# A change to a kernel

A Trainium2 kernel in Tile for eight cores. Each change is traced through the code before it is run; then its result is given, and at the end why.

## The reference

~~~python
import numpy as np
import jax
import jax.numpy as jnp
def _softmax(x, axis=-1):
    return jax.nn.softmax(x, axis=axis)
def _gelu(x):
    return jax.nn.gelu(x, approximate=True)
def _silu(x):
    return jax.nn.silu(x)
def _sigmoid(x):
    return jax.nn.sigmoid(x)
def _layernorm(x, axis=-1, eps=1e-05):
    m = jnp.mean(x, axis=axis, keepdims=True)
    v = jnp.var(x, axis=axis, keepdims=True)
    return (x - m) / jnp.sqrt(v + eps)
def _scatter_add(tgt, idx, src, axis=0):
    return tgt.at[idx].add(src)
def _segment_sum(src, seg, n):
    return jax.ops.segment_sum(src, seg, n)
kernel_name = 'mk_xattn_ffn_d1_seqx_r4_336b1c'
def setup_float32(seed: int=0):
    np.random.seed(seed)
    _w = jnp.asarray
    def _rec_inputs():
        import jax
        import jax.numpy as jnp
        _rk = jax.random.key(0)
        x = -0.0002928 + 1 * jax.random.normal(jax.random.fold_in(_rk, 1), (8, 256, 256), jnp.float32)
        _lenS = 256 - jax.random.randint(jax.random.fold_in(_rk, 7), (8,), 0, max(1, 256 // 4) + 1, jnp.int32)
        _lenS2 = 256 - jax.random.randint(jax.random.fold_in(_rk, 8), (8,), 0, max(1, 256 // 4) + 1, jnp.int32)
        _ctx_1024P = jax.random.normal(jax.random.fold_in(_rk, 11), (8, 16, 256), jnp.float32)
        _ctx_1024c = jax.random.dirichlet(jax.random.fold_in(_rk, 511), 0.3 * jnp.ones((16,), jnp.float32), (8, 256))
        _ctx_1024t = jnp.einsum('bsk,bkd->bsd', _ctx_1024c, _ctx_1024P)
        _ctx_1024t = _ctx_1024t * jax.lax.rsqrt(jnp.mean(jnp.square(_ctx_1024t)) + 1e-12) * 0.953939
        ctx_1024 = -1.39393e-06 + 0.999914 * (_ctx_1024t + 0.3 * jax.random.normal(jax.random.fold_in(_rk, 611), (8, 256, 256), jnp.float32))
        return (x, ctx_1024)
    x, ctx_1024 = _rec_inputs()
    def _L0_xattn_setup():
        import jax, jax.numpy as jnp
        import numpy as np
        E_PHI = 256
        E_F = 256
        HID = 256
        N_HEADS = 16
        HEAD_DIM = HID // N_HEADS
        key = jax.random.key(0)
        ks = jax.random.split(key, 9)
        B, S = (2, 512)
        s = 0.02
        return {'q': jax.random.normal(ks[0], (B, S, E_PHI), jnp.float32), 'k': jax.random.normal(ks[1], (B, S, E_PHI), jnp.float32), 'v': jax.random.normal(ks[2], (B, S, E_F), jnp.float32), 'W_q': jax.random.normal(ks[3], (E_PHI, HID), jnp.float32) * s, 'W_k': jax.random.normal(ks[4], (E_PHI, HID), jnp.float32) * s, 'W_v': jax.random.normal(ks[5], (E_F, HID), jnp.float32) * s, 'b_v': jax.random.normal(ks[6], (HID,), jnp.float32) * s, 'W_o': jax.random.normal(ks[7], (HID, E_F), jnp.float32) * s, 'b_o': jax.random.normal(ks[8], (E_F,), jnp.float32) * s}
    _L0_xattn_all = _L0_xattn_setup()
    _L0_xattn_in = {k: v for k, v in _L0_xattn_all.items() if k in ('W_q', 'W_k', 'W_v', 'b_v', 'W_o', 'b_o')}
    del _L0_xattn_all
    def _L0_ffn_setup():
        import jax, jax.numpy as jnp
        import numpy as np
        E = 8
        K = 2
        CAP_FACTOR = 1.0
        key = jax.random.key(0)
        k0, k1, k2, k3 = jax.random.split(key, 4)
        B, S, M, H = (4, 512, 256, 1024)
        x = jax.random.normal(k0, (B, S, M), jnp.float32)
        wg = jax.random.normal(k1, (M, E), jnp.float32) * 0.02
        w1 = jax.random.normal(k2, (E, M, H), jnp.float32) * 0.02
        b1 = jnp.zeros((E, H), jnp.float32)
        w2 = jax.random.normal(k3, (E, H, M), jnp.float32) * 0.02
        b2 = jnp.zeros((E, M), jnp.float32)
        return {'x': x, 'wg': wg, 'w1': w1, 'b1': b1, 'w2': w2, 'b2': b2}
    _L0_ffn_all = _L0_ffn_setup()
    _L0_ffn_in = {k: v for k, v in _L0_ffn_all.items() if k in ('wg', 'w1', 'b1', 'w2', 'b2')}
    del _L0_ffn_all
    return {'x': x, 'ctx_1024': ctx_1024, 'L0_xattn_W_q': _L0_xattn_in['W_q'], 'L0_xattn_W_k': _L0_xattn_in['W_k'], 'L0_xattn_W_v': _L0_xattn_in['W_v'], 'L0_xattn_b_v': _L0_xattn_in['b_v'], 'L0_xattn_W_o': _L0_xattn_in['W_o'], 'L0_xattn_b_o': _L0_xattn_in['b_o'], 'L0_ffn_wg': _L0_ffn_in['wg'], 'L0_ffn_w1': _L0_ffn_in['w1'], 'L0_ffn_b1': _L0_ffn_in['b1'], 'L0_ffn_w2': _L0_ffn_in['w2'], 'L0_ffn_b2': _L0_ffn_in['b2']}
def reference_float32(x, ctx_1024, L0_xattn_W_q, L0_xattn_W_k, L0_xattn_W_v, L0_xattn_b_v, L0_xattn_W_o, L0_xattn_b_o, L0_ffn_wg, L0_ffn_w1, L0_ffn_b1, L0_ffn_w2, L0_ffn_b2):
    import jax
    import jax.numpy as jnp
    def _L0_xattn_ref(q, k, v, W_q, W_k, W_v, b_v, W_o, b_o):
        import jax, jax.numpy as jnp
        import numpy as np
        E_PHI = 256
        E_F = 256
        HID = 256
        N_HEADS = 16
        HEAD_DIM = HID // N_HEADS
        B, S, _ = q.shape
        qh = (q @ W_q).reshape(B, S, N_HEADS, HEAD_DIM)
        kh = (k @ W_k).reshape(B, S, N_HEADS, HEAD_DIM)
        vh = (v @ W_v + b_v).reshape(B, S, N_HEADS, HEAD_DIM)
        scale = 1.0 / jnp.sqrt(jnp.float32(HEAD_DIM))
        scores = jnp.einsum('bihd,bjhd->bhij', qh, kh) * scale
        i = jnp.arange(S)[:, None]
        j = jnp.arange(S)[None, :]
        keep = (j < i) | (i == 0) & (j == 0)
        scores = jnp.where(keep, scores, jnp.float32(-jnp.inf))
        probs = jax.nn.softmax(scores, axis=-1)
        attn = jnp.einsum('bhij,bjhd->bihd', probs, vh).reshape(B, S, HID)
        return attn @ W_o + b_o
    def _L0_ffn_ref(x, wg, w1, b1, w2, b2):
        import jax, jax.numpy as jnp
        import numpy as np
        E = 8
        K = 2
        CAP_FACTOR = 1.0
        B, S, M = x.shape
        N = B * S
        capacity = int(CAP_FACTOR * K * N // E)
        xt = x.reshape(N, M)
        logits = xt @ wg
        scores = jax.nn.softmax(logits, axis=-1)
        topv, topi = jax.lax.top_k(scores, K)
        topv = topv / jnp.sum(topv, axis=-1, keepdims=True)
        masks = jax.nn.one_hot(topi.T, E, dtype=jnp.int32)
        flat = masks.reshape(K * N, E)
        locs = jnp.cumsum(flat, axis=0) - 1
        pos = jnp.sum(locs * flat, axis=-1).reshape(K, N).T
        valid = pos < capacity
        gate = topv * valid.astype(topv.dtype)
        pos_c = jnp.where(valid, pos, 0)
        xk = xt[:, None, :] * valid[..., None].astype(xt.dtype)
        disp = jnp.zeros((E, capacity, M), xt.dtype)
        disp = disp.at[topi, pos_c].add(xk)
        h = jax.nn.relu(jnp.einsum('ecm,emh->ech', disp, w1) + b1[:, None, :])
        y = jnp.einsum('ech,ehm->ecm', h, w2) + b2[:, None, :]
        out = jnp.sum(gate[..., None] * y[topi, pos_c], axis=1)
        return out.reshape(B, S, M)
    x = x + _L0_xattn_ref(_layernorm(x, axis=-1), ctx_1024, ctx_1024, L0_xattn_W_q, L0_xattn_W_k, L0_xattn_W_v, L0_xattn_b_v, L0_xattn_W_o, L0_xattn_b_o)
    x = x + _L0_ffn_ref(_layernorm(x, axis=-1), L0_ffn_wg, L0_ffn_w1, L0_ffn_b1, L0_ffn_w2, L0_ffn_b2)
    return x
_drawn_inputs = setup_float32
def setup_float32(seed=0):
    import zlib
    import numpy as np
    out = dict(_drawn_inputs(seed))
    spreads = {'L0_ffn_b1': (0.0, 0.1), 'L0_ffn_b2': (0.0, 0.1)}
    factors = {'L0_xattn_W_q': 7.937, 'L0_xattn_W_k': 7.055, 'L0_xattn_b_v': 4.772}
    for name, (base, spread) in spreads.items():
        noise = np.random.default_rng([zlib.crc32(name.encode()), seed]).standard_normal(out[name].shape)
        drawn = base * np.exp(spread * noise) if base else spread * noise
        out[name] = jnp.asarray(drawn.astype(out[name].dtype))
    for name, factor in factors.items():
        out[name] = (out[name] * factor).astype(out[name].dtype)
    return out
def setup_inputs():
    return {k: jnp.asarray(v).astype(jnp.bfloat16) for k, v in setup_float32(0).items()}
def reference(**inputs):
    out = reference_float32(**{k: v.astype(jnp.float32) for k, v in inputs.items()})
    return jax.tree.map(lambda v: v.astype(jnp.bfloat16), out)
~~~

## The kernel

This version passes the check below. Lines that stand in the diff are not repeated here, as marked.

~~~python
import contextlib
import numpy as np
import ml_dtypes
import concourse.bass as bass
from concourse import mybir
BF = mybir.dt.bfloat16
F32 = mybir.dt.float32
I32 = mybir.dt.int32
U32 = mybir.dt.uint32
ET = mybir.EngineType
ALU = mybir.AluOpType
ACT = mybir.ActivationFunctionType
AX = mybir.AxisListType
R8 = ("core_a", "core_b", "hbm")
NEG = -1.0e30
C_ID, C_ON, C_KR, A_END = 0, 128, 256, 258
C_N0, C_N1, C_T0, C_T1, M_END = 0, 128, 256, 384, 512
C_US, C_IO, C_E8, C_END = 0, 128, 640, 648
def input_shard_spec():
    return {"x": (R8, None, None), "ctx_1024": (R8, None, None)}
def _tables():
    p = np.arange(128)[:, None]
    f = np.arange(128)[None, :]
    a = np.zeros((128, A_END), np.float32)
    a[:, C_ID:C_ID + 128] = p == f
    a[:, C_KR] = -(p[:, 0] % 32 == 16).astype(np.float32)
    a[:, C_ON:C_ON + 128] = 1.0
    m = np.zeros((128, M_END), np.float32)
    c = np.zeros((128, C_END), np.float32)
    strict = np.where(f < p, 0.0, NEG)
    first = strict.copy()
    first[0, 0] = 0.0
    m[:, C_N0:C_N0 + 128] = first
    m[:, C_N1:C_N1 + 128] = strict
    m[:, C_T0:C_T0 + 128] = first.T
    m[:, C_T1:C_T1 + 128] = strict.T
    c[:, C_US:C_US + 128] = p < f
    c[:, C_IO:C_IO + 512] = np.arange(512)[None, :] - 256.0
    c[:, C_E8:C_E8 + 8] = np.arange(8)[None, :]
    rank = np.zeros((8, 128, 8), np.float32)
    for r in range(8):
        rank[r, :, :r] = 1.0
    bf = ml_dtypes.bfloat16
    return a.astype(bf), m.astype(bf), c.astype(bf), rank
def kernel(tc, ins, outs):
    nc = tc.nc
    out = outs[0]
    V, S, G, T = nc.vector, nc.scalar, nc.gpsimd, nc.tensor
    atab, mtab, ctab, rtab = _tables()
    atab = nc.inline_tensor(atab, "atab")
    mtab = nc.inline_tensor(mtab, "mtab")
    ctab = nc.inline_tensor(ctab, "ctab")
    rtab = nc.inline_tensor(rtab, "rtab")
    with contextlib.ExitStack() as es:
        cp = es.enter_context(tc.tile_pool(name="consts", bufs=1))
# ... lines 56 to 63 stand in the diff
            return ps.tile(list(shape), dt, tag="e", bufs=2, name=name)
        def one(name, shape=(128, 512), dt=F32):
            return ps.tile(list(shape), dt, tag="q", bufs=2, name=name)
        S.preload_act_table_set("natural_log_exp_and_others")
        x_sb = ap.tile([128, 2, 256], BF, name="x_sb")
        c_sb = ap.tile([128, 2, 256], BF, name="c_sb")
        cta = cp.tile([128, A_END], BF, name="cta")
        mt = cp.tile([128, M_END], BF, name="mt")
        ct = cp.tile([128, C_END], BF, name="ct")
        wraw = {n: wp.tile([128, 2, 256], BF, name="w" + n) for n in "qkvo"}
        ld = lambda n: ins["L0_xattn_W_" + n][:, :].rearrange("(k p) f -> p k f", p=128)
# ... lines 75 to 81 stand in the diff
        nc.sync.dma_start(out=cta[:], in_=atab[:, :])
        nc.sync.dma_start(out=wraw["q"][:], in_=ld("q"))
        nc.sync.dma_start(out=wraw["k"][:], in_=ld("k"))
        nc.sync.dma_start(out=mt[:], in_=mtab[:, :])
        nc.sync.dma_start(out=wraw["v"][:], in_=ld("v"))
# ... lines 87 to 96 stand in the diff
            b = wp.tile([128, 8, 256], BF, name=f"w2_{e}")
            nc.sync.dma_start(out=a[:], in_=ins["L0_ffn_w1"][e].rearrange("(k p) h -> p k h", p=128))
            nc.sync.dma_start(out=b[:], in_=ins["L0_ffn_w2"][e].rearrange("(k p) h -> p k h", p=128))
            w1.append(a)
            w2.append(b)
        pid = nc.sync.partition_id()
        nc.sync.dma_start(out=rt[:], in_=rtab[bass.ds(pid, 1), :, :].rearrange("o p r -> (o p) r"))
        ident = cta[:, C_ID:C_ID + 128]
        ones = cta[:, C_ON:C_ON + 128]
        ustrict = ct[:, C_US:C_US + 128]
        zz = cp.tile([128, 512], BF, name="zz")
        wqp = wp.tile([128, 2, 16, 32], BF, name="wqp")
        wkp = wp.tile([128, 2, 16, 32], BF, name="wkp")
        krow = cp.tile([128, 1], F32, name="krow")
        eps = cp.tile([128, 1], F32, name="eps")
        mpad = ap.tile([128, 2, 16, 32], BF, name="mpad")
        va = ap.tile([128, 2, 16, 17], BF, name="va")
        xn = ap.tile([128, 2, 256], BF, name="xn")
        cT = ap.tile([128, 2, 256], BF, name="cT")
        xT = ap.tile([128, 2, 256], BF, name="xT")
        kb = ap.tile([128, 4, 256], BF, name="kb")
        qb = ap.tile([128, 4, 256], BF, name="qb")
# ... lines 119 to 129 stand in the diff
        rden = ap.tile([128, 2, 16], F32, name="rden")
# ... lines 131 to 142 stand in the diff
            return mt[:, c:c + 128].unsqueeze(1).to_broadcast([128, 4, 128])
        def transp_t(w, src, t):
            for k in range(2):
                T.transpose(w[:, k, :], src[:, t, k * 128:(k + 1) * 128], ident)
# ... lines 147 to 152 stand in the diff
        dummy(5)
        mv1 = tp.tile([128, 2, 2], F32, name="mv1")
        for t in range(2):
            st = tp.tile([128, 6], F32, name=f"st1{t}", tag="st")
            V.bn_stats(out=st[:], in_=x_sb[:, t, :])
            V.bn_aggr(out=mv1[:, t, :], in_=st[:])
        rs1 = tp.tile([128, 2], F32, name="rs1")
        S.activation(out=rs1[:], in_=mv1[:, :, 1], func=ACT.Ln, bias=eps[:])
        S.activation(out=rs1[:], in_=rs1[:], func=ACT.Exp, scale=-0.5)
        cps_ = [ex(f"tpc{t}", (128, 2, 128), BF) for t in range(2)]
        for t in range(2):
            transp_t(cps_[t], c_sb, t)
        dummy(2)
        vcopy(cT[:, :, 0:128], cps_[0][:])
        scopy(cT[:, :, 128:256], cps_[1][:])
        V.tensor_copy(out=krow[:], in_=cta[:, C_KR:C_KR + 1])
        for t in range(2):
            V.tensor_scalar(out=xn[:, t, :], in0=x_sb[:, t, :], scalar1=mv1[:, t, 0:1], scalar2=rs1[:, t:t + 1], op0=ALU.subtract, op1=ALU.mult)
        V.tensor_scalar(out=wqp[:, :, :, 0:16], in0=wraw["q"][:].rearrange("p k (h c) -> p k h c", c=16), scalar1=0.25, scalar2=None, op0=ALU.mult)
        V.tensor_copy(out=wkp[:, :, :, 0:16], in_=wraw["k"][:].rearrange("p k (h c) -> p k h c", c=16))
        xps_ = [ex(f"tpx{t}", (128, 2, 128), BF) for t in range(2)]
        for t in range(2):
            transp_t(xps_[t], xn, t)
            (scopy if t else vcopy)(xT[:, :, t * 128:(t + 1) * 128], xps_[t][:])
        qps = [one(f"qps{i}", (128, 2, 256)) for i in range(2)]
        kps = [big(f"kps{i}") for i in range(2)]
        for q in range(4):
            for k in range(2):
                T.matmul(kps[q // 2][:, (q % 2) * 256:(q % 2 + 1) * 256], lhsT=wkp[:, k, 4 * q:4 * q + 4, :].rearrange("p h c -> p (h c)"), rhs=cT[:, k, :], start=(k == 0), stop=(k == 1))
        for q in range(4):
            for k in range(2):
                T.matmul(qps[q // 2][:, q % 2, :], lhsT=wqp[:, k, 4 * q:4 * q + 4, :].rearrange("p h c -> p (h c)"), rhs=xT[:, k, :], start=(k == 0 and q % 2 == 0), stop=(k == 1), skip_group_check=True)
        for hf in range(2):
            S.activation(out=kb[:, 2 * hf:2 * hf + 2, :].rearrange("p q t -> p (q t)"), in_=kps[hf][:], func=ACT.Identity, bias=krow[:])
        V.tensor_copy(out=qb[:, 0:2, :], in_=qps[0][:])
        S.copy(out=qb[:, 2:4, :], in_=qps[1][:])
        def vproj():
            vps = ex("vps", (128, 2, 256))
            for t in range(2):
                T.matmul(vps[:, t], lhsT=ones[0:1, :], rhs=brow[:, 0, :], start=True, stop=False)
                for k in range(2):
                    T.matmul(vps[:, t], lhsT=cT[:, k, t * 128:(t + 1) * 128], rhs=wraw["v"][:, k, :], start=False, stop=(k == 1))
            S.copy(out=va[:, :, :, 0:16], in_=vps[:].rearrange("p t (h c) -> p t h c", c=16))
        def pair(tiles, lhs, rhs, jp, mask):
            for q in range(4):
                for j2 in range(2):
                    P = slice(64 * jp + 32 * j2, 64 * jp + 32 * j2 + 32)
                    T.matmul(tiles[j2][:, q * 128:(q + 1) * 128], lhsT=lhs(P, q), rhs=rhs(P, q), start=(q == 0 or mask is None), stop=(mask is None), skip_group_check=True)
            if mask is not None:
                for j2 in range(2):
                    T.matmul(tiles[j2][:], lhsT=ident, rhs=mask4(mask), start=False, stop=True, skip_group_check=True)
            return [w[:].rearrange("p (q i) -> p q i", q=4) for w in tiles]
        def sunit(nm, t, jt, jp, mask):
            return pair([big(f"{nm}{jp}{j2}") for j2 in range(2)], lambda P, q: qb[P, q, t * 128:(t + 1) * 128], lambda P, q: kb[P, q, jt * 128:(jt + 1) * 128], jp, mask)
        def tunit(blk, kt, t, jp, mask, al):
            us = pair([al(f"t{blk}{jp}{j2}") for j2 in range(2)], lambda P, q: kb[P, q, kt * 128:(kt + 1) * 128], lambda P, q: qb2[P, q, t * 128:(t + 1) * 128], jp, mask)
            for j2 in range(2):
                S.activation(out=pT[:, blk].rearrange("p (q j) i -> p j q i", j=4)[:, 2 * jp + j2], in_=us[j2], func=ACT.Exp)
        mx4 = mpad[:].rearrange("p t (q j) c -> p t j q c", j=4)
        def addmax(t, jp, eng):
            P = slice(64 * jp, 64 * jp + 64)
            for q in range(4):
                T.matmul(qps[q // 2][P, q % 2, t * 128:(t + 1) * 128], lhsT=mpad[:, t, 4 * q + 2 * jp:4 * q + 2 * jp + 2, :].rearrange("p h c -> p (h c)"), rhs=ident, start=False, stop=True, skip_group_check=True)
            for i in range(2):
                eng(qb2[P, 2 * i:2 * i + 2, t * 128:(t + 1) * 128], qps[i][P, :, t * 128:(t + 1) * 128])
        def rmax(dst, u):
            V.tensor_reduce(out=dst, in_=u, axis=AX.X, op=ALU.max)
        def s0(jp):
            return sunit("s0_", 0, 0, jp, C_N0)
        def s1(jt, jp):
            return sunit(f"s1{jt}_", 1, jt, jp, C_N1 if jt else None)
        def max0(jp, us):
            for j2 in range(2):
                rmax(mx4[:, 0, 2 * jp + j2, :, 16], us[j2])
        def max1(jt, jp, us):
            for j2 in range(2):
                rmax(mtmp[:, jp, jt, j2], us[j2])
        def both1(jp):
            V.tensor_tensor(out=mx4[:, 1, 2 * jp:2 * jp + 2, :, 16], in0=mtmp[:, jp, 0], in1=mtmp[:, jp, 1], op=ALU.max)
        def t0(jp, al):
            tunit(0, 0, 0, jp, C_T0, al)
        def t1(jp, al):
            tunit(1, 0, 1, jp, None, al)
        def t2(jp, al):
            tunit(2, 1, 1, jp, C_T1, al)
        def small_setup():
            wsum = big("wsum", (128, 8))
            for k in range(2):
                T.matmul(wsum[:], lhsT=ones, rhs=wg[:, k, :], start=(k == 0), stop=(k == 1))
# ... lines 242 to 250 stand in the diff
        u = s0(0)
        max0(0, u)
        vproj()
        u = s1(1, 0)
        max1(1, 0, u)
        both1(0)
        addmax(0, 0, scopy)
        u = s0(1)
        max0(1, u)
        t0(0, ex)
        addmax(1, 0, scopy)
        u = s1(0, 1)
        max1(0, 1, u)
        t1(0, ex)
        u = s1(1, 1)
        max1(1, 1, u)
        both1(1)
        addmax(0, 1, scopy)
        t2(0, ex)
        t0(1, big)
        addmax(1, 1, vcopy)
# ... lines 272 to 288 stand in the diff
            V.tensor_tensor(out=at[:, t].rearrange("p (h c) -> p h c", c=16), in0=av4[:, :, 0:16], in1=rden[:, t, :].unsqueeze(2).to_broadcast([128, 16, 16]), op=ALU.mult)
        def attT(t):
            w = ex(f"tpa{t}", (128, 2, 128), BF)
# ... lines 292 to 318 stand in the diff
            V.bn_stats(out=st[:], in_=ow[t][:, 0])
# ... lines 320 to 343 stand in the diff
        cum = ap.tile([128, 2, 2, 8], BF, name="cum")
        idf = ap.tile([128, 2, 2], F32, name="idf")
# ... lines 346 to 400 stand in the diff
        with tc.collective(replica_groups=[list(range(8))], shared_outs=[call[:]], sems=1) as cc:
            (recv,) = cc.sems
            inc = cc.remote_dma_broadcast_einops(call[:], cnt[:], remote_sem=recv, repeat="R p f -> S p R f")
            cc.wait_inc(recv, inc, acquire=[call[:]])
        df = ap.tile([128, 2], F32, name="df")
        rr = ap.tile([128, 2, 2], F32, name="rr")
        g1 = ap.tile([128, 2, 2], F32, name="g1")
        prod = ap.tile([128, 2, 2, 2, 8], F32, name="prod")
        ro = ap.tile([128, 2, 8], F32, name="ro")
        slot = ap.tile([128, 2, 2, 2], F32, name="slot")
        cw = ap.tile([128, 8, 16], F32, name="cw")
        gk = ap.tile([128, 2, 2], F32, name="gk")
        gm = ap.tile([128, 2, 2, 512], BF, name="gm")
        gte = ap.tile([128, 2, 8], BF, name="gte")
        gTe = ap.tile([8, 2, 128], BF, name="gTe")
        G.tensor_tensor(out=df[:], in0=mx[:, :, 1], in1=mx[:, :, 0], op=ALU.subtract)
        G.tensor_tensor(out=df[:], in0=df[:], in1=rs2[:], op=ALU.mult)
        G.tensor_tensor(out=ro[:], in0=lsel[:], in1=offc[:, 0:8].unsqueeze(1).to_broadcast([128, 2, 8]), op=ALU.add)
        G.tensor_tensor(out=prod[:, 0], in0=msk[:], in1=ro[:].unsqueeze(1).to_broadcast([128, 2, 2, 8]), op=ALU.mult)
        def addtree(z, n):
            while n > 1:
                n //= 2
                G.tensor_tensor(out=z(0, n), in0=z(0, n), in1=z(n, 2 * n), op=ALU.add)
        addtree(lambda a, b: prod[:, 0, :, :, a:b], 8)
        G.tensor_tensor(out=cw[:], in0=call[:], in1=rt[:].unsqueeze(2).to_broadcast([128, 8, 16]), op=ALU.mult)
        G.tensor_tensor(out=cw[:, :, 8:16], in0=cw[:, :, 8:16], in1=call[:, :, 0:8], op=ALU.add)
        addtree(lambda a, b: cw[:, a:b], 8)
        G.tensor_tensor(out=prod[:, 1], in0=lp[:], in1=cw[:, 0].rearrange("p (k e) -> p k e", k=2).unsqueeze(2).to_broadcast([128, 2, 2, 8]), op=ALU.add)
        G.tensor_tensor(out=prod[:, 1], in0=prod[:, 1], in1=msk[:], op=ALU.mult)
        addtree(lambda a, b: prod[:, 1, :, :, a:b], 8)
        G.tensor_scalar(out=gk[:], in0=prod[:, 1, :, :, 0], scalar1=512.0, scalar2=None, op0=ALU.is_lt)
        def gates():
            S.activation(out=rr[:, 1, :], in_=df[:], func=ACT.Exp)
            V.tensor_scalar(out=rr[:, 0, :], in0=rr[:, 1, :], scalar1=1.0, scalar2=None, op0=ALU.add)
            V.reciprocal(out=g1[:, 0, :], in_=rr[:, 0, :])
            V.tensor_tensor(out=g1[:, 1, :], in0=g1[:, 0, :], in1=rr[:, 1, :], op=ALU.mult)
            G.tensor_tensor(out=gk[:], in0=gk[:], in1=g1[:], op=ALU.mult)
            G.tensor_tensor(out=prod[:, 1], in0=msk[:], in1=gk[:].unsqueeze(3).to_broadcast([128, 2, 2, 8]), op=ALU.mult)
            G.tensor_tensor(out=gte[:], in0=prod[:, 1, 0], in1=prod[:, 1, 1], op=ALU.add)
        def gmat(t, k):
            V.tensor_scalar(out=gm[:, t, k, :], in0=ct[:, C_IO:C_IO + 512], scalar1=prod[:, 0, k, t, 0:1], scalar2=gk[:, k, t:t + 1], op0=ALU.is_equal, op1=ALU.mult)
            if k:
# ... lines 443 to 449 stand in the diff
            d = bank(f"d{e}", "d", 2)
# ... lines 451 to 479 stand in the diff
            for st in range(4):
                T.transpose(gp[:, st, t * 128:(t + 1) * 128], gm[:, t, 0, st * 128:(st + 1) * 128], ident)
        dispatch(0)
# ... lines 483 to 490 stand in the diff
            if e + 3 < 8:
                dispatch(e + 3)
            if e + 5 < 8:
                onehot(e + 5)
            if e == 1:
                gates()
            if 3 <= e < 7:
                gmat((e - 3) // 2, (e - 3) % 2)
            if e + 1 < 8:
                layer1(e + 1)
            layer2(e)
        gp = bank("gp", "d", 2, (128, 4, 256), BF)
        gtrans(0)
        gtrans(1)
        vcopy(gT[:], gp[:])
        gtp = bank("gtp", "h", 4, (8, 2, 128), BF)
        for t in range(2):
            T.transpose(gtp[:, t, :], gte[:, t, :], ident)
        scopy(gTe[:], gtp[:])
        ysl = ap.tile([128, 4, 256], BF, name="ysl")
        for st in range(4):
            yp = bank(f"yp{st}", "h", 4, (128, 256), BF)
            for m in range(2):
                T.transpose(yp[:, m * 128:(m + 1) * 128], yT[:, m, st * 128:(st + 1) * 128], ident)
            (scopy if st % 2 else vcopy)(ysl[:, st], yp[:])
        fin = [ap.tile([128, 256], BF, name=f"fin{t}") for t in range(2)]
        every = [ap.tile([128, 8, 256], BF, name=f"every{t}") for t in range(2)]
        for t in range(2):
            comb = bank(f"comb{t}", "d", 2, (128, 256))
            T.matmul(comb[:], lhsT=gTe[:, t, :], rhs=b2sb[:], start=True, stop=False)
            for st in range(4):
                T.matmul(comb[:], lhsT=gT[:, st, t * 128:(t + 1) * 128], rhs=ysl[:, st], start=False, stop=(st == 3))
            V.tensor_tensor(out=fin[t][:], in0=comb[:], in1=acc[:, t], op=ALU.add)
        sched.__exit__(None, None, None)
        with tc.collective(replica_groups=[list(range(8))], shared_outs=[every[0][:], every[1][:]], sems=2) as cc:
            incs = [cc.remote_dma_broadcast_einops(every[t][:], fin[t][:], remote_sem=cc.sems[t], repeat="R p f -> S p R f") for t in range(2)]
            for t in range(2):
                cc.wait_inc(cc.sems[t], incs[t], acquire=[every[t][:]])
        for t in range(2):
            for h in range(2):
                (nc.sync if h else nc.scalar).dma_start(out=out[4 * h:4 * h + 4, t * 128:(t + 1) * 128, :].rearrange("r p d -> p r d"), in_=every[t][:, 4 * h:4 * h + 4])
~~~

## The check

Each version is built for the chip and then run in the instruction-level simulator with its race detector on. The run must end, and the outputs must be finite and agree with the reference within bounds. A version can fail by a data race, a semaphore race, a deadlock, NaN or inf, wrong values, a read of memory that it has not written, or a refusal by the build. The simulator fills memory that was never written with NaN and refuses most reads of bytes that still belong to an earlier tile. Tile gives a tile its slot at its first write; tiles of one tag take their slots in the order in which the code first writes them, while other ready work may be reordered; a deadlock over slots is found when the kernel is built.

## Change 1, to the kernel above

~~~diff
--- before.py
+++ after.py
@@ -56,8 +56,7 @@
         wp = es.enter_context(tc.tile_pool(name="weights", bufs=1))
         ap = es.enter_context(tc.tile_pool(name="acts", bufs=1))
         tp = es.enter_context(tc.tile_pool(name="tmp", bufs=2))
-        ps1 = contextlib.ExitStack()
-        ps = ps1.enter_context(tc.tile_pool(name="ps", bufs=1, space=bass.MemoryType.PSUM))
+        ps = es.enter_context(tc.tile_pool(name="ps", bufs=1, space=bass.MemoryType.PSUM))
         def big(name, shape=(128, 512), dt=F32):
             return ps.tile(list(shape), dt, tag="w", bufs=4, name=name)
         def ex(name, shape=(128, 512), dt=F32):
@@ -75,7 +74,8 @@
         rt = cp.tile([128, 8], F32, name="rt")
         brow = cp.tile([1, 2, 256], BF, name="brow")
         wg = wp.tile([128, 2, 8], BF, name="wg")
-        b1raw = cp.tile([64, 128], BF, name="b1raw")
+        b1p = cp.tile([128, 128], BF, name="b1p")
+        boT = cp.tile([128, 2], BF, name="boT")
         b2sb = cp.tile([8, 256], BF, name="b2sb")
         nc.sync.dma_start(out=x_sb[:], in_=ins["x"][0].rearrange("(a p) d -> p a d", p=128))
         nc.scalar.dma_start(out=c_sb[:], in_=ins["ctx_1024"][0].rearrange("(a p) d -> p a d", p=128))
@@ -87,10 +87,11 @@
         nc.sync.dma_start(out=brow[:, 0, :], in_=ins["L0_xattn_b_v"][:].unsqueeze(0))
         nc.sync.dma_start(out=brow[:, 1, :], in_=ins["L0_xattn_b_o"][:].unsqueeze(0))
         nc.sync.dma_start(out=wg[:], in_=ins["L0_ffn_wg"][:, :].rearrange("(k p) e -> p k e", p=128))
-        nc.sync.dma_start(out=b1raw[:], in_=ins["L0_ffn_b1"][:, :].rearrange("e (t p) -> (e t) p", p=128))
         nc.sync.dma_start(out=wraw["o"][:], in_=ld("o"))
+        nc.sync.dma_start(out=boT[:], in_=ins["L0_xattn_b_o"][:].rearrange("(k p) -> p k", p=128))
         nc.sync.dma_start(out=ct[:], in_=ctab[:, :])
         nc.sync.dma_start(out=b2sb[:], in_=ins["L0_ffn_b2"][:, :])
+        nc.sync.dma_start(out=b1p[0:64, :], in_=ins["L0_ffn_b1"][:, :].rearrange("e (t p) -> (e t) p", p=128))
         w1, w2 = [], []
         for e in range(8):
             a = wp.tile([128, 2, 1024], BF, name=f"w1_{e}")
@@ -119,11 +120,13 @@
         qb2 = ap.tile([128, 4, 256], BF, name="qb2")
         pT = ap.tile([128, 3, 16, 128], BF, name="pT")
         mtmp = ap.tile([128, 2, 2, 2, 4], F32, name="mtmp")
-        b1T = cp.tile([128, 64], F32, name="b1T")
+        crow = cp.tile([1, 16], F32, name="crow")
+        xrT = ap.tile([128, 2, 256], BF, name="xrT")
+        woT = wp.tile([128, 2, 256], BF, name="woT")
+        wgo = wp.tile([128, 2, 2, 8], BF, name="wgo")
         wgc = wp.tile([128, 2, 8], F32, name="wgc")
         wgh = wp.tile([128, 2, 2, 8], BF, name="wgh")
         acc = ap.tile([128, 2, 256], F32, name="acc")
-        accT = ap.tile([128, 2, 256], BF, name="accT")
         x2 = ap.tile([128, 2, 256], BF, name="x2")
         at = ap.tile([128, 2, 256], BF, name="at")
         aT = ap.tile([128, 2, 256], BF, name="aT")
@@ -131,12 +134,16 @@
         mx = ap.tile([128, 2, 8], F32, name="mx")
         idx = ap.tile([128, 2, 8], U32, name="idx")
         rs2 = ap.tile([128, 2], F32, name="rs2")
+        nmr = ap.tile([128, 2], F32, name="nmr")
         V.memset(zz[:], 0.0)
         V.memset(wqp[:], 0.0)
         V.memset(eps[:], 1e-5)
         G.memset(wkp[:], 0.0)
         G.memset(mpad[:], 0.0)
         G.memset(va[:, :, :, 16:17], 1.0)
+        G.memset(b1p[64:128, :], 0.0)
+        G.memset(crow[:, 0:8], 1.0)
+        G.memset(crow[:, 8:16], 0.0)
         vcopy = lambda o, i: V.tensor_copy(out=o, in_=i)
         scopy = lambda o, i: S.copy(out=o, in_=i)
         def mask4(c):
@@ -147,6 +154,12 @@
         sched = tc.manual_schedule(engines={ET.PE, ET.DVE, ET.Activation})
         sched.__enter__()
         warm = big("warm")
+        creg = {}
+        for eng, et in ((T, ET.PE), (S, ET.Activation), (V, ET.DVE)):
+            for v in (1, 2, 256):
+                r = nc.alloc_register(et, f"c{v}_{et.name}")
+                eng.reg_mov(r, v)
+                creg[et, v] = r
         def dummy(n, cols=512):
             for i in range(n):
                 T.matmul(warm[:, 0:cols], lhsT=zz[:, 0:128], rhs=zz[:, 0:cols], start=True, stop=True)
@@ -242,9 +255,6 @@
             V.scalar_tensor_tensor(out=wgc[:], in0=wsum[:].unsqueeze(1).to_broadcast([128, 2, 8]), scalar=-1.0 / 256, in1=wg[:], op0=ALU.mult, op1=ALU.add)
             V.tensor_copy(out=wgh[:, 0], in_=wgc[:])
             V.tensor_tensor(out=wgh[:, 1], in0=wgc[:], in1=wgh[:, 0], op=ALU.subtract)
-            bp = big("bp", (128, 64), BF)
-            T.transpose(bp[:], b1raw[:], ident[0:64, 0:64])
-            V.tensor_copy(out=b1T[:], in_=bp[:])
         small_setup()
         u = s1(0, 0)
         max1(0, 0, u)
@@ -272,17 +282,45 @@
         t1(1, big)
         t2(1, ex)
         avp = {}
+        xrp = one("xrp", (128, 2, 256), BF)
+        wop = one("wop", (128, 2, 256), BF)
+        for t in range(2):
+            for k in range(2):
+                T.transpose(xrp[:, k, t * 128:(t + 1) * 128], x_sb[:, t, k * 128:(k + 1) * 128], ident)
+        vcopy(xrT[:], xrp[:])
+        for t in range(2):
+            for k in range(2):
+                T.transpose(wop[:, k, t * 128:(t + 1) * 128], wraw["o"][:, t, k * 128:(k + 1) * 128], ident)
+        vcopy(woT[:], wop[:])
+        for t in range(2):
+            avp[t] = one(f"avp{t}")
+        lps = [avp[t][:, 304:312] for t in range(2)]
+        wgp = avp[0][:, 288:304].rearrange("p (k e) -> p k e", k=2)
+        def dummy2(n):
+            for i in range(n):
+                T.matmul(avp[1][:, 320:512], lhsT=zz[:, 0:128], rhs=zz[:, 0:192], start=True, stop=True, skip_group_check=True)
+        for k in range(2):
+            for i in range(4):
+                kd, hl = i % 2, i // 2
+                T.matmul(wgp[:, k], lhsT=woT[:, kd, k * 128:(k + 1) * 128], rhs=wgh[:, hl, kd, :], start=(i == 0), stop=(i == 3), skip_group_check=True)
+        V.tensor_copy(out=wgo[:, 0], in_=wgp)
+        V.tensor_tensor(out=wgo[:, 1], in0=wgp, in1=wgo[:, 0], op=ALU.subtract)
+        for t in range(2):
+            for i in range(4):
+                kd, hl = i % 2, i // 2
+                T.matmul(lps[t], lhsT=xrT[:, kd, t * 128:(t + 1) * 128], rhs=wgh[:, hl, kd, :], start=(i == 0), stop=False, skip_group_check=True)
+                T.matmul(lps[t], lhsT=boT[:, kd:kd + 1].to_broadcast([128, 128]), rhs=wgh[:, hl, kd, :], start=False, stop=False, skip_group_check=True)
         def av(t):
-            a = avp[t] = one(f"avp{t}")
+            a = avp[t]
             for j in range(4):
                 for q in range(4):
                     h = 4 * q + j
                     o = a[:, h * 17:h * 17 + 17]
                     if t == 0:
-                        T.matmul(o, lhsT=pT[:, 0, h, :], rhs=va[:, 0, h, :], start=True, stop=True)
+                        T.matmul(o, lhsT=pT[:, 0, h, :], rhs=va[:, 0, h, :], start=True, stop=True, skip_group_check=True)
                     else:
-                        T.matmul(o, lhsT=pT[:, 1, h, :], rhs=va[:, 0, h, :], start=True, stop=False)
-                        T.matmul(o, lhsT=pT[:, 2, h, :], rhs=va[:, 1, h, :], start=False, stop=True)
+                        T.matmul(o, lhsT=pT[:, 1, h, :], rhs=va[:, 0, h, :], start=True, stop=False, skip_group_check=True)
+                        T.matmul(o, lhsT=pT[:, 2, h, :], rhs=va[:, 1, h, :], start=False, stop=True, skip_group_check=True)
         def norm(t):
             av4 = avp[t][:, 0:272].rearrange("p (h c) -> p h c", c=17)
             V.reciprocal(out=rden[:, t, :], in_=av4[:, :, 16])
@@ -292,27 +330,19 @@
             transp_t(w, at, t)
             scopy(aT[:, :, t * 128:(t + 1) * 128], w[:])
         ow = {}
-        def oproj(t):
-            ts_ = slice(t * 128, (t + 1) * 128)
+        def oproj0(t):
             w = ow[t] = big(f"ow{t}", (128, 2, 256))
-            ot = ex(f"ot{t}", (128, 2, 128))
-            for m in range(2):
-                T.matmul(ot[:, m], lhsT=x_sb[:, t, m * 128:(m + 1) * 128], rhs=ident, start=True, stop=False)
-                T.matmul(ot[:, m], lhsT=brow[:, 1, m * 128:(m + 1) * 128], rhs=ones[0:1, :], start=False, stop=False)
-                for k in range(2):
-                    T.matmul(ot[:, m], lhsT=wraw["o"][:, k, m * 128:(m + 1) * 128], rhs=aT[:, k, ts_], start=False, stop=(k == 1))
-            scopy(accT[:, :, ts_], ot[:])
             T.matmul(w[:, 0], lhsT=ident, rhs=x_sb[:, t], start=True, stop=False)
             T.matmul(w[:, 0], lhsT=ones[0:1, :], rhs=brow[:, 1, :], start=False, stop=False)
-            for k in range(2):
-                T.matmul(w[:, 0], lhsT=aT[:, k, ts_], rhs=wraw["o"][:, k, :], start=False, stop=(k == 1))
+        def oproj(t):
+            for k in range(2):
+                T.matmul(ow[t][:, 0], lhsT=aT[:, k, t * 128:(t + 1) * 128], rhs=wraw["o"][:, k, :], start=False, stop=(k == 1))
         def logits(t):
-            lps = one(f"lps{t}", (128, 8))
             for i in range(4):
                 k, hl = i % 2, i // 2
-                T.matmul(lps[:], lhsT=accT[:, k, t * 128:(t + 1) * 128], rhs=wgh[:, hl, k, :], start=(i == 0), stop=(i == 3))
-            V.max(out=mx[:, t, :], in_=lps[:])
-            V.max_index(out=idx[:, t, :], in_max=mx[:, t, :], in_values=lps[:])
+                T.matmul(lps[t], lhsT=aT[:, k, t * 128:(t + 1) * 128], rhs=wgo[:, hl, k, :], start=False, stop=(i == 3), skip_group_check=True)
+            V.max(out=mx[:, t, :], in_=lps[t])
+            V.max_index(out=idx[:, t, :], in_max=mx[:, t, :], in_values=lps[t])
         mv2 = tp.tile([128, 2, 2], F32, name="mv2")
         def stats(t):
             st = tp.tile([128, 6], F32, name=f"st2{t}", tag="st")
@@ -320,24 +350,23 @@
             V.bn_aggr(out=mv2[:, t, :], in_=st[:])
             S.activation(out=rs2[:, t:t + 1], in_=mv2[:, t, 1:2], func=ACT.Ln, bias=eps[:])
             S.activation(out=rs2[:, t:t + 1], in_=rs2[:, t:t + 1], func=ACT.Exp, scale=-0.5)
-            scopy(acc[:, t], ow[t][:, 0])
         def norm2(t):
-            V.tensor_scalar(out=x2[:, t], in0=ow[t][:, 0], scalar1=mv2[:, t, 0:1], scalar2=rs2[:, t:t + 1], op0=ALU.subtract, op1=ALU.mult)
+            V.scalar_tensor_tensor(out=nmr[:, t:t + 1], in0=mv2[:, t, 0:1], scalar=-1.0, in1=rs2[:, t:t + 1], op0=ALU.mult, op1=ALU.mult)
+            S.activation(out=x2[:, t], in_=ow[t][:, 0], func=ACT.Identity, scale=rs2[:, t:t + 1], bias=nmr[:, t:t + 1])
         av(0)
         norm(0)
         av(1)
         attT(0)
         norm(1)
+        oproj0(0)
+        logits(0)
+        attT(1)
         oproj(0)
-        attT(1)
-        stats(0)
+        oproj0(1)
+        logits(1)
         oproj(1)
-        logits(0)
-        stats(1)
-        logits(1)
-        norm2(0)
         def bank(name, tag, bufs, shape=(128, 2, 256), dt=F32):
-            return ps.tile(list(shape), dt, tag=tag, bufs=bufs, name=name)
+            return ps.tile(list(shape), dt, tag={"h": "w", "d": "e", "y": "q"}[tag], bufs=bufs, name=name)
         e8 = ct[:, C_E8:C_E8 + 8].unsqueeze(1).unsqueeze(1).to_broadcast([128, 2, 2, 8])
         msk = ap.tile([128, 2, 2, 8], BF, name="msk")
         m12 = ap.tile([128, 2, 8], BF, name="m12")
@@ -346,55 +375,68 @@
         V.tensor_copy(out=idf[:], in_=idx[:, :, 0:2].rearrange("p t k -> p k t"))
         i4 = idf[:].unsqueeze(3).to_broadcast([128, 2, 2, 8])
         V.tensor_tensor(out=msk[:], in0=e8, in1=i4, op=ALU.is_equal)
+        V.tensor_tensor(out=cum[:], in0=e8, in1=i4, op=ALU.is_gt)
         V.tensor_tensor(out=m12[:], in0=msk[:, 0], in1=msk[:, 1], op=ALU.add)
-        V.tensor_tensor(out=cum[:], in0=e8, in1=i4, op=ALU.is_gt)
-        ra = one("ra")
-        cb = one("cb")
-        for k in range(2):
-            T.matmul(ra[:, 0:16], lhsT=ustrict, rhs=msk[:, k].rearrange("p t e -> p (t e)"), start=(k == 0), stop=False, skip_group_check=True)
-        for k in range(2):
-            T.matmul(ra[:, 8:16], lhsT=ones, rhs=msk[:, k, 0, :], start=False, stop=(k == 1), skip_group_check=True)
-        for t in range(2):
-            T.matmul(cb[:, 0:8], lhsT=ones, rhs=m12[:, t, :], start=(t == 0), stop=(t == 1))
+        yy = [bank(f"y{i}", "y", 2) for i in range(2)]
+        for y in yy:
+            T.matmul(y[:].rearrange("p a b -> p (a b)"), lhsT=zz[:, 0:128], rhs=zz[:], start=True, stop=True)
+        ra = ex("ra")
+        cb = ex("cb")
+        lq = ra[:, 16:48].rearrange("p (k t e) -> p k t e", k=2, t=2)
         for k in range(2):
             for t in range(2):
-                T.matmul(cb[:, 8:16], lhsT=ones, rhs=cum[:, k, t, :], start=(k == 0 and t == 0), stop=(k == 1 and t == 1))
-        for t in range(2):
-            T.matmul(cb[:, 16:32], lhsT=ones, rhs=msk[:, :, t, :], start=(t == 0), stop=(t == 1))
-        lq = ra[:, 16:48].rearrange("p (k t e) -> p k t e", k=2, t=2)
+                T.matmul(cb[:, 0:8], lhsT=ones, rhs=msk[:, k, t, :], start=(k == 0 and t == 0), stop=(k == 1 and t == 1), skip_group_check=True)
+        for t in range(2):
+            T.matmul(cb[:, 16:32], lhsT=ones, rhs=msk[:, :, t, :], start=(t == 0), stop=(t == 1), skip_group_check=True)
+        for k in range(2):
+            for t in range(2):
+                T.matmul(cb[:, 8:16], lhsT=ones, rhs=cum[:, k, t, :], start=(k == 0 and t == 0), stop=(k == 1 and t == 1), skip_group_check=True)
+        for k in range(2):
+            T.matmul(ra[:, 8:16], lhsT=ones, rhs=msk[:, k, 0, :], start=(k == 0), stop=False, skip_group_check=True)
+        for k in range(2):
+            T.matmul(ra[:, 0:8], lhsT=ustrict, rhs=msk[:, k, 0, :], start=(k == 0), stop=(k == 1), skip_group_check=True)
+            T.matmul(ra[:, 8:16], lhsT=ustrict, rhs=msk[:, k, 1, :], start=False, stop=(k == 1), skip_group_check=True)
         T.matmul(ra[:, 16:48], lhsT=ustrict, rhs=msk[:].rearrange("p k t e -> p (k t e)"), start=True, stop=False, skip_group_check=True)
         T.matmul(lq[:, :, 1, :], lhsT=ones, rhs=msk[:, :, 0, :], start=False, stop=True, skip_group_check=True)
+        stats(0)
+        stats(1)
         lsel = ap.tile([128, 2, 8], F32, name="lsel")
-        V.scalar_tensor_tensor(out=lsel[:], in0=m12[:], scalar=-256.0, in1=ra[:, 0:16].rearrange("p (t e) -> p t e", t=2), op0=ALU.mult, op1=ALU.add)
         pe_ = [[ap.tile([128, 256], BF, name=f"pe{t}_{e}") for e in range(8)] for t in range(2)]
         def onehot(e):
             for t in range(2):
-                V.tensor_scalar(out=pe_[t][e][:], in0=ct[:, C_IO:C_IO + 256], scalar1=lsel[:, t, e:e + 1], scalar2=None, op0=ALU.is_equal)
+                o, i = pe_[t][e][:], ct[:, C_IO:C_IO + 256]
+                if e >= 2:
+                    o, i = (z.shape_from_register(V.shape_register(e)) for z in (o, i))
+                V.tensor_scalar(out=o, in0=i, scalar1=lsel[:, t, e:e + 1], scalar2=None, op0=ALU.is_equal)
+        ni = ap.tile([1, 16], I32, name="ni")
+        V.tensor_tensor(out=ni[:], in0=cb[0:1, 0:16], in1=crow[:], op=ALU.max)
+        V.scalar_tensor_tensor(out=lsel[:], in0=m12[:], scalar=-256.0, in1=ra[:, 0:16].rearrange("p (t e) -> p t e", t=2), op0=ALU.mult, op1=ALU.add)
+        norm2(0)
         norm2(1)
         onehot(0)
-        ni = ap.tile([1, 16], I32, name="ni")
-        V.tensor_scalar(out=ni[:, 0:8], in0=cb[0:1, 0:8], scalar1=1.0, scalar2=None, op0=ALU.max)
-        V.tensor_copy(out=ni[:, 8:16], in_=cb[0:1, 8:16])
         offc = ap.tile([128, 24], F32, name="offc")
         V.tensor_copy(out=offc[:], in_=cb[:, 8:32])
+        lp = ap.tile([128, 2, 2, 8], F32, name="lp")
+        V.tensor_copy(out=lp[:], in_=lq)
         onehot(1)
         why = "counts and prefix sums of the 512 local assignments"
         offv = None
         for eng, et in ((T, ET.PE), (S, ET.Activation), (V, ET.DVE)):
             _, nv = nc.values_load_multi_w_load_instructions(ni[0:1, 0:8], [et], min_val=1, max_val=256, skip_runtime_bounds_check_because=why)
-            if et == ET.Activation:
+            o1, o2, o256 = (creg[et, v] for v in (1, 2, 256))
+            if et == ET.PE:
+                for g in range(2):
+                    eng.move_shape([eng.shape_register(16 + 4 * g + i) for i in range(4)], [[(0, nv[4 * g + i]), (o1, o2), (o1, o1), (o1, o1)] for i in range(4)])
+            for g in range(2):
+                    eng.move_shape([eng.shape_register(8 + 4 * g + i) for i in range(4)], [[(o1, nv[4 * g + i]), (o256, o2), (o1, o1), (o1, o1)] for i in range(4)])
+            if et != ET.Activation:
+                for g in range(2):
+                    eng.move_shape([eng.shape_register(4 * g + i) for i in range(4)], [[(o1, nv[4 * g + i]), (o1, o1), (o1, o1), (o1, o1)] for i in range(4)])
+            else:
                 _, offv = nc.values_load_multi_w_load_instructions(ni[0:1, 8:16], [et], min_val=0, max_val=512, skip_runtime_bounds_check_because=why)
-            for g in range(2):
-                eng.move_shape([eng.shape_register(4 * g + i) for i in range(4)], [[(1, nv[4 * g + i])] for i in range(4)])
-            if et != ET.PE:
-                for g in range(2):
-                    eng.move_shape([eng.shape_register(8 + 4 * g + i) for i in range(4)], [[(1, nv[4 * g + i]), (256, 2)] for i in range(4)])
-        lp = ap.tile([128, 2, 2, 8], F32, name="lp")
-        V.tensor_copy(out=lp[:], in_=lq)
         onehot(2)
-        ps1.close()
-        ps = es.enter_context(tc.tile_pool(name="ps2", bufs=1, space=bass.MemoryType.PSUM))
-        yy = [bank(f"y{i}", f"y{i}", 1) for i in range(2)]
+        for t in range(2):
+            scopy(acc[:, t], ow[t][:, 0])
         cnt = ap.tile([128, 16], F32, name="cnt")
         G.tensor_copy(out=cnt[:], in_=offc[:, 8:24])
         call = ap.tile([128, 8, 16], F32, name="call")
@@ -443,7 +485,7 @@
                 V.tensor_tensor(out=gm[:, t, 0], in0=gm[:, t, 0], in1=gm[:, t, 1], op=ALU.add)
         xd = [ap.tile([128, 2, 256], BF, name=f"xd{e}") for e in range(8)]
         yT = ap.tile([128, 2, 768], BF, name="yT")
-        hT = [[ap.tile([128, 256], BF, name=f"hT{i}_{ht}") for ht in range(8)] for i in range(2)]
+        hT = [[ap.tile([128, 2, 256], BF, name=f"hT{i}_{hp}") for hp in range(4)] for i in range(2)]
         r1 = lambda eng, a, e: a.shape_from_register(eng.shape_register(e))
         r2 = lambda eng, a, e: a.shape_from_register(eng.shape_register(8 + e))
         def dispatch(e):
@@ -451,29 +493,29 @@
             for m in range(2):
                 for t in range(2):
                     T.matmul(r1(T, d[:, m], e), lhsT=x2[:, t, m * 128:(m + 1) * 128], rhs=r1(T, pe_[t][e][:], e), start=(t == 0), stop=(t == 1), skip_group_check=True)
-            if e % 2:
+            if e == 0:
                 S.activation(out=r2(S, xd[e][:], e), in_=r2(S, d[:], e), func=ACT.Copy)
             else:
                 V.tensor_copy(out=r2(V, xd[e][:], e), in_=r2(V, d[:], e))
         def layer1(e):
             for hp in range(4):
                 h = bank(f"h{e}_{hp}", "h", 4)
-                for j in range(2):
-                    ht = 2 * hp + j
-                    for k in range(2):
-                        T.matmul(r1(T, h[:, j], e), lhsT=w1[e][:, k, ht * 128:(ht + 1) * 128], rhs=r1(T, xd[e][:, k], e), start=(k == 0), stop=(k == 1), skip_group_check=True)
-                for j in range(2):
-                    ht = 2 * hp + j
-                    bias = b1T[:, e * 8 + ht:e * 8 + ht + 1]
-                    if j:
-                        S.activation(out=r1(S, hT[e % 2][ht][:], e), in_=r1(S, h[:, j], e), func=ACT.Relu, bias=bias)
-                    else:
-                        V.tensor_scalar(out=r1(V, hT[e % 2][ht][:], e), in0=r1(V, h[:, j], e), scalar1=bias, scalar2=0.0, op0=ALU.add, op1=ALU.max)
+                c = e * 8 + 2 * hp
+                sel = ident[:, c:c + 2].unsqueeze(2).to_broadcast([128, 2, 256])
+                T.matmul(r2(T, h[:], e), lhsT=b1p[:], rhs=sel.shape_from_register(T.shape_register(16 + e)), start=True, stop=False, skip_group_check=True)
+                for k in range(2):
+                    for j in range(2):
+                        ht = 2 * hp + j
+                        T.matmul(r1(T, h[:, j], e), lhsT=w1[e][:, k, ht * 128:(ht + 1) * 128], rhs=r1(T, xd[e][:, k], e), start=False, stop=(k == 1), skip_group_check=True)
+                if hp % 2:
+                    S.activation(out=r2(S, hT[e % 2][hp][:], e), in_=r2(S, h[:], e), func=ACT.Relu)
+                else:
+                    V.tensor_scalar(out=r2(V, hT[e % 2][hp][:], e), in0=r2(V, h[:], e), scalar1=0.0, scalar2=None, op0=ALU.max)
         def layer2(e):
             y = yy[e % 2]
             for m in range(2):
                 for ht in range(8):
-                    T.matmul(r1(T, y[:, m], e), lhsT=w2[e][:, ht, m * 128:(m + 1) * 128], rhs=r1(T, hT[e % 2][ht][:], e), start=(ht == 0), stop=(ht == 7), skip_group_check=True)
+                    T.matmul(r1(T, y[:, m], e), lhsT=w2[e][:, ht, m * 128:(m + 1) * 128], rhs=r1(T, hT[e % 2][ht // 2][:, ht % 2], e), start=(ht == 0), stop=(ht == 7), skip_group_check=True)
             S.activation(out=yT[:, :, bass.ds(offv[e], 256)], in_=y[:], func=ACT.Copy)
         gT = ap.tile([128, 4, 256], BF, name="gT")
         def gtrans(t):
@@ -483,8 +525,6 @@
         dispatch(1)
         onehot(3)
         dispatch(2)
-        for y in yy:
-            T.matmul(y[:].rearrange("p a b -> p (a b)"), lhsT=zz[:, 0:128], rhs=zz[:], start=True, stop=True)
         layer1(0)
         onehot(4)
         for e in range(8):
~~~

### Trace

1. Hunks in order.
- Pool `ps` moves to `es`; `ps1` and the later `ps2` are gone.
- `b1raw` becomes `b1p` [128,128]; `boT` [128,2] is added. Their DMAs move or are added.
- `b1T` and `accT` go. `crow`, `xrT`, `woT`, `wgo` and `nmr` arrive, with GpSimd memsets of `b1p[64:128]` and `crow`.
- Constant registers `creg` (1, 2, 256) per engine.
- `bp` transpose removed from `small_setup`.
- New tag "q" tiles `xrp` and `wop`; `avp[0..1]` are opened early. `wgp` lies in `avp[0][:,288:304]`, `lps[t]` in `avp[t][:,304:312]`. `av` gets `skip_group_check`.
- `oproj` is split; `logits` finishes in `lps[t]`; `norm2` moves to ScalarE.
- `bank` maps h/d/y to w/e/q. `yy` is opened early, and `ra`/`cb` are reordered on tag "e".
- Shape registers: V and T 0–7, all three engines 8–15, T 16–23.
- `hT` becomes [128,2,256] pairs; the b1 bias enters by matmul through `sel`.

2. Pool space: "w" 4 + "e" 2 + "q" 2 = 8 banks, the whole PSUM. `bank` passes the same bufs (h 4, d 2, y 2). The sum fits, since `ps2` no longer exists.

3. Could tag "q" deadlock? The order of first writes is qps0, qps1, xrp, wop, avp0, avp1, yy0, yy1. xrp needs qps0's last reader, in `addmax(1,1,vcopy)`, which stands earlier. avp0 follows `vcopy(xrT[:], xrp[:])`, avp1 follows `vcopy(woT[:], wop[:])`, and yy0/yy1 follow `norm` and `V.max_index` on `lps`, all earlier in the code. No cycle appears. On tag "e", `ra`/`cb` are read by `ni`, `lsel`, `offc`, `lp` before `dispatch(0)`.

4. New operands. `b1p` rows 0–63 come from the DMA and 64–127 from the memset, so the 128-row contraction has no unwritten bytes. `sel` gives out[p,j,i] = b1p[8e+2hp+j, p], the intended bias. `ni` takes one PSUM input (`cb`) and one SBUF input (`crow`), within VectorE's limit of one PSUM tensor. ScalarE no longer uses registers 0–7: its calls in `dispatch` and `layer1` are `r2`. `nmr` = -mean·rs matches the Identity affine. The `boT` load moves 2-byte runs; the Trainium skill describes that as one descriptor per element, which is slow, not illegal.

5. `layer1`: the first trip e=0, hp=0 has the bias matmul with `start=True` over both halves, n columns each, then four matmuls with `start=False`. There is one start in the bank, so all of them add. Trips e=3 and e=7 are the same with another c (24 and 56 at hp=0). The reads cover exactly the n columns through `r2`.

6. Accumulation in `avp[0]`. For t=0 the first matmul into columns 304:312 has `start=(i == 0)`, followed by seven with `start=False`. The partial is x·wgh + b_o·wgh, left open. Then `av(0)` runs 16 matmuls, each with `start=True, stop=True`, into columns 0:272 of the same bank, on all 128 partitions. Then `logits(0)` issues `T.matmul(lps[t], ..., start=False, stop=(i == 3), ...)`. Question: do the bits of columns 304:312 survive the sixteen starts?

7. The Trainium skill's PSUM page states that a first matmul clears the written-bits of the whole 2 KiB bank over the quadrants it writes, not only its own columns, and that a later one without the flag overwrites where the bit is clear. `avp[0]` is [128,512] F32, exactly 2 KiB, so columns 0:272 and 304:312 share one bank. The bits of `lps[0]` are therefore clear after `av(0)`. `logits(0)` at i=0 overwrites; i=1..3 add to that. The x and b_o parts are lost.

8. Could the simulator clear only the columns written? The passing code tests this: `pair` with a mask uses `start=(q == 0 or mask is None)`, so q=1..3 write with `start=False` into tag "w" banks. Those banks rotate over four slots, and `warm`'s has been fully written by `dummy`. Were only the columns of q=0 cleared, columns 128:512 would add to stale scores and the passing version would be wrong. So the clear covers the bank there too.

9. Is PE order different from code order? `tc.manual_schedule` names ET.PE, and `logits(0)` reads `aT`, made from `av(0)`'s output through `norm(0)` and `attT(0)`. So `logits(0)` follows `av(0)` in any case. For the partial `lps` matmuls to follow `av(0)` instead would need a reordering that the listed PE engine gives no reason to expect. `av(1)` does the same to `lps[1]` in `avp[1]`: each h has one `start=True`.

10. Effect: `V.max` and `V.max_index` take logits holding only the attention term. The residual x dominates the router input in the reference, so many tokens choose other experts. All the values stay finite. `skip_group_check=True` on these calls leaves no visible check on the group.

11. `ra`: `ra[:, 8:16]` gets ones·msk with start at k=0, and adds at k=1. Then `T.matmul(ra[:, 0:8], lhsT=ustrict, ..., start=(k == 0), ...)` clears the bank's bits, and the next `ra[:, 8:16]` matmul with `start=False` overwrites. The t=0 totals vanish, so tokens of t=1 get local positions starting again at 0. `pe_` then has two tokens on one slot, and `xd` sums two rows. Later `ra[:,16:48]` starts only after both are finished, and its own pair adds correctly: between them comes no further start.

12. `cb`: columns 0:8 close before 16:32 starts, and that closes before 8:16 starts. Data are kept when bits are cleared, so those sums stand. Counts remain within 1 to 256 per expert, so the shape registers stay in range and no hang or out-of-bounds access follows from the wrong routing.

13. Weighing: two faults, in `lps` and in `ra`, both certain in code order and both silent and finite. `lps` is met first. No race, deadlock or space refusal was found in the printed lines; the remaining doubt is a builder rule on the element-wise `boT` load or the broadcast stationary operand. The forecast is that the run would end with finite outputs that disagree with the reference.

Verdict before the run: it gives wrong values (chance of passing: 5 in 100).

### Result

The version gave wrong values.

~~~text
AssertionError: relative error 1.717660e-01 > 2e-2
assert 0.1717659824808242 < 0.02
~~~

## Trying a fix

Steps 6, 7 and 11 already name both faults. The message's relative error of 1.717660e-01 against the bound 2e-2 is one figure for the whole output. It fits routing from `lps` without its x and b_o parts, and slots from `ra` without the t=0 totals. A repair needs one bit-clearing start per open bank.

~~~diff
--- before.py
+++ after.py
@@ -318,7 +318,7 @@
                     o = a[:, h * 17:h * 17 + 17]
                     if t == 0:
-                        T.matmul(o, lhsT=pT[:, 0, h, :], rhs=va[:, 0, h, :], start=True, stop=True, skip_group_check=True)
+                        T.matmul(o, lhsT=pT[:, 0, h, :], rhs=va[:, 0, h, :], start=False, stop=True, skip_group_check=True)
                     else:
-                        T.matmul(o, lhsT=pT[:, 1, h, :], rhs=va[:, 0, h, :], start=True, stop=False, skip_group_check=True)
+                        T.matmul(o, lhsT=pT[:, 1, h, :], rhs=va[:, 0, h, :], start=False, stop=False, skip_group_check=True)
                         T.matmul(o, lhsT=pT[:, 2, h, :], rhs=va[:, 1, h, :], start=False, stop=True, skip_group_check=True)
         def norm(t):
@@ -395,5 +395,5 @@
             T.matmul(ra[:, 8:16], lhsT=ones, rhs=msk[:, k, 0, :], start=(k == 0), stop=False, skip_group_check=True)
         for k in range(2):
-            T.matmul(ra[:, 0:8], lhsT=ustrict, rhs=msk[:, k, 0, :], start=(k == 0), stop=(k == 1), skip_group_check=True)
+            T.matmul(ra[:, 0:8], lhsT=ustrict, rhs=msk[:, k, 0, :], start=False, stop=(k == 1), skip_group_check=True)
             T.matmul(ra[:, 8:16], lhsT=ustrict, rhs=msk[:, k, 1, :], start=False, stop=(k == 1), skip_group_check=True)
         T.matmul(ra[:, 16:48], lhsT=ustrict, rhs=msk[:].rearrange("p k t e -> p (k t e)"), start=True, stop=False, skip_group_check=True)
~~~

The start of each `lps[t]` group clears its bank, so every `av` column is overwritten at its first write and added to at its second, while columns 304:312 keep their partial. In `ra`, the start on 8:16 leaves 0:8 clear in the same way. Slots, tiles and counts stay as they were. The risk is a PE order other than the code's, or a third fault, perhaps in the register shapes, which the wrong routing hid. Both seem small. Chance of passing: 88 in 100.

The patched version passed the check.

The pass shows that the three edited lines together suffice; the patched version was not run on a chip. No run tested the `av` lines and the `ra[:, 0:8]` line apart, so neither share of the error is measured. The patch cures both faults and gives up no part of the change. "added to at its second" holds for t=1 alone: a t=0 column has a single `av` write. "one bit-clearing start per open bank" is stricter than the rule: the passing version keeps the start on `ra[:, 16:48]`, which follows the last matmul into columns 0:16, and the `wgp` starts in `avp[0]`, which precede the `lps[0]` group. A start does harm when a later matmul with `start=False` is still to add to a sum that stood in that bank before it, in the quadrants it writes. `dummy2` still has `start=True` on `avp[1]`; no printed line calls it, but a call between `lps[1]` and `logits(1)` would bring the fault back.

## Why change 1 failed

The deciding rule is that of the Trainium skill's PSUM page: the first flag clears the written-bits of the whole bank in the quadrants written, and a later matmul without it overwrites where the bit is clear.

The kernel before was safe because the logits had their own tile `lps{t}`, and `ra` was opened by one start over 0:16 with no further start until the group ended. A chip would lose the same sums: the page measured this clearing on trn2, with no error raised.

The trace in hindsight. Steps 6 and 7 decided it for the logits, and step 11 named the second fault. Step 8's inference from `pair` agrees with the result, and the patched version leans on it too: its `av` columns are first written without a start. The doubt of step 13 about the `boT` load and the broadcast stationary operand is settled: the version built, and the patched version keeps both. Step 9 rests on PE keeping code order under `manual_schedule`, and step 10's "The residual x dominates" was not computed; neither is contradicted. How much each fault adds was not measured.

To carry over. When an accumulation is opened early and finished late inside a PSUM bank that other groups share, list every matmul with `start=True` on that bank between the first and last step. Each one clears the open group's bits in the quadrants it writes, even in disjoint columns.
